# Set-up phase reordered: first x load ahead of the small operands, the A-power chain and D/C transposes started two x-transpose steps later, and x loads 4 and 5 issued earlier on the sync queue

A Trainium2 kernel in raw Bass, reviewed for correctness before it was run.

## The reference

~~~python
import numpy as np
import jax
import jax.numpy as jnp
def _softmax(x, axis=-1):
    return jax.nn.softmax(x, axis=axis)
def _gelu(x):
    return jax.nn.gelu(x, approximate=True)
def _silu(x):
    return jax.nn.silu(x)
def _sigmoid(x):
    return jax.nn.sigmoid(x)
def _layernorm(x, axis=-1, eps=1e-05):
    m = jnp.mean(x, axis=axis, keepdims=True)
    v = jnp.var(x, axis=axis, keepdims=True)
    return (x - m) / jnp.sqrt(v + eps)
def _scatter_add(tgt, idx, src, axis=0):
    return tgt.at[idx].add(src)
def _segment_sum(src, seg, n):
    return jax.ops.segment_sum(src, seg, n)
kernel_name = 'mk_seq_postln_d1_jaxref_r4_c0add1'
def setup_inputs(seed: int=0):
    np.random.seed(seed)
    _w = jnp.asarray
    def _L0_attn_setup():
        import jax, jax.numpy as jnp
        import numpy as np
        HIDDEN = 256
        STATE = 16
        BATCH = 4
        SEQ = 1024
        LN_EPS = 1e-05
        key = jax.random.key(seed)
        k_x, k_a, k_b, k_c, k_d = jax.random.split(key, 5)
        x = jax.random.normal(k_x, (BATCH, SEQ, HIDDEN), dtype=jnp.float32)
        A = jax.random.normal(k_a, (STATE, STATE), dtype=jnp.float32) * 0.1
        B = jax.random.normal(k_b, (STATE, HIDDEN), dtype=jnp.float32) * 0.1
        C = jax.random.normal(k_c, (HIDDEN, STATE), dtype=jnp.float32) * 0.1
        D = jax.random.normal(k_d, (HIDDEN, HIDDEN), dtype=jnp.float32) * 0.1
        gamma = jnp.ones((HIDDEN,), dtype=jnp.float32)
        beta = jnp.zeros((HIDDEN,), dtype=jnp.float32)
        return {'x': x, 'A': A, 'B': B, 'C': C, 'D': D, 'gamma': gamma, 'beta': beta}
    _L0_attn_in = _L0_attn_setup()
    def _L0_ffn_setup():
        import jax, jax.numpy as jnp
        import numpy as np
        BLOCK = 16
        _GRID = jnp.array([0.0, 0.5, 1.0, 1.5, 2.0, 3.0, 4.0, 6.0], dtype=jnp.float32)
        _MID = jnp.array([0.25, 0.75, 1.25, 1.75, 2.5, 3.5, 5.0], dtype=jnp.float32)
        def fp4_quant_dequant(x):
            shape = x.shape
            xb = x.reshape(shape[:-1] + (shape[-1] // BLOCK, BLOCK))
            scale = jnp.max(jnp.abs(xb), axis=-1, keepdims=True) / 6.0
            scale = jnp.maximum(scale, jnp.float32(1e-12))
            xn = xb / scale
            idx = jnp.searchsorted(_MID, jnp.abs(xn))
            q = _GRID[idx] * jnp.sign(xn) * scale
            return q.reshape(shape)
        def fp4_linear(x, w):
            xq = fp4_quant_dequant(x)
            wq = fp4_quant_dequant(w)
            return jnp.einsum('bsk,nk->bsn', xq, wq)
        key = jax.random.key(seed)
        k1, k2, k3, k4 = jax.random.split(key, 4)
        H, I = (256, 704)
        x = jax.random.normal(k1, (4, 1024, H), dtype=jnp.float32)
        w_gate = jax.random.normal(k2, (I, H), dtype=jnp.float32) * 0.02
        w_up = jax.random.normal(k3, (I, H), dtype=jnp.float32) * 0.02
        w_down = jax.random.normal(k4, (H, I), dtype=jnp.float32) * 0.02
        return {'x': x, 'w_gate': w_gate, 'w_up': w_up, 'w_down': w_down}
    _L0_ffn_in = _L0_ffn_setup()
    _d = {'L0_attn_x': _L0_attn_in['x'], 'L0_attn_A': _L0_attn_in['A'], 'L0_attn_B': _L0_attn_in['B'], 'L0_attn_C': _L0_attn_in['C'], 'L0_attn_D': _L0_attn_in['D'], 'L0_attn_gamma': _L0_attn_in['gamma'], 'L0_attn_beta': _L0_attn_in['beta'], 'L0_ffn_w_gate': _L0_ffn_in['w_gate'], 'L0_ffn_w_up': _L0_ffn_in['w_up'], 'L0_ffn_w_down': _L0_ffn_in['w_down']}
    _x0 = _d['L0_attn_x']
    _d['L0_attn_x'] = jax.random.normal(jax.random.fold_in(jax.random.key(seed), 1), (4, 2048, 256), dtype=_x0.dtype)
    del _x0
    return _d
def reference(L0_attn_x, L0_attn_A, L0_attn_B, L0_attn_C, L0_attn_D, L0_attn_gamma, L0_attn_beta, L0_ffn_w_gate, L0_ffn_w_up, L0_ffn_w_down):
    def _L0_attn_ref(x, A, B, C, D, gamma, beta):
        import jax, jax.numpy as jnp
        import numpy as np
        HIDDEN = 256
        STATE = 16
        BATCH = 4
        SEQ = 1024
        LN_EPS = 1e-05
        xB = jnp.einsum('bsh,nh->bsn', x, B)
        xD = jnp.einsum('bsh,oh->bso', x, D)
        def step(state, xb_t):
            state = state @ A.T + xb_t
            return (state, state)
        init = jnp.zeros((x.shape[0], A.shape[0]), dtype=x.dtype)
        _, states = jax.lax.scan(step, init, jnp.swapaxes(xB, 0, 1))
        states = jnp.swapaxes(states, 0, 1)
        out = jnp.einsum('bsn,hn->bsh', states, C) + xD
        mu = jnp.mean(out, axis=-1, keepdims=True)
        var = jnp.mean(jnp.square(out - mu), axis=-1, keepdims=True)
        out = (out - mu) * jax.lax.rsqrt(var + LN_EPS) * gamma + beta
        return out
    def _L0_ffn_ref(x, w_gate, w_up, w_down):
        import jax, jax.numpy as jnp
        import numpy as np
        BLOCK = 16
        _GRID = jnp.array([0.0, 0.5, 1.0, 1.5, 2.0, 3.0, 4.0, 6.0], dtype=jnp.float32)
        _MID = jnp.array([0.25, 0.75, 1.25, 1.75, 2.5, 3.5, 5.0], dtype=jnp.float32)
        def fp4_quant_dequant(x):
            shape = x.shape
            xb = x.reshape(shape[:-1] + (shape[-1] // BLOCK, BLOCK))
            scale = jnp.max(jnp.abs(xb), axis=-1, keepdims=True) / 6.0
            scale = jnp.maximum(scale, jnp.float32(1e-12))
            xn = xb / scale
            idx = jnp.searchsorted(_MID, jnp.abs(xn))
            q = _GRID[idx] * jnp.sign(xn) * scale
            return q.reshape(shape)
        def fp4_linear(x, w):
            xq = fp4_quant_dequant(x)
            wq = fp4_quant_dequant(w)
            return jnp.einsum('bsk,nk->bsn', xq, wq)
        gate = fp4_linear(x, w_gate)
        y = fp4_linear(x, w_up)
        h = jax.nn.silu(gate) * y
        return fp4_linear(h, w_down)
    x = L0_attn_x
    x = _layernorm(x + _L0_attn_ref(x, L0_attn_A, L0_attn_B, L0_attn_C, L0_attn_D, L0_attn_gamma, L0_attn_beta), axis=-1)
    x = _layernorm(x + _L0_ffn_ref(x, L0_ffn_w_gate, L0_ffn_w_up, L0_ffn_w_down), axis=-1)
    return x
_drawn_inputs = setup_inputs
def setup_inputs(seed=0):
    import zlib
    import numpy as np
    out = dict(_drawn_inputs(seed))
    spreads = {'L0_attn_gamma': (1.0, 0.2), 'L0_attn_beta': (0.0, 0.1)}
    factors = {}
    for name, (base, spread) in spreads.items():
        noise = np.random.default_rng([zlib.crc32(name.encode()), seed]).standard_normal(out[name].shape)
        drawn = base * np.exp(spread * noise) if base else spread * noise
        out[name] = jnp.asarray(drawn.astype(out[name].dtype))
    for name, factor in factors.items():
        out[name] = (out[name] * factor).astype(out[name].dtype)
    return out
~~~

## The kernel before

This version passed the check below.

Parts that the change does not touch are left out, as marked.

~~~python
from contextlib import ExitStack
import concourse.bass as bass
from concourse import mybir
F32 = mybir.dt.float32
F32R = mybir.dt.float32r
ALU = mybir.AluOpType
ACT = mybir.ActivationFunctionType
AX_X = mybir.AxisListType.X
P = 128
CHUNK = 8
SUPER = 8
BLOCK = 16
LN_EPS = 1e-5
MAGIC = float(2 ** 22)
LEAST = 1.25 * MAGIC
MIN_SCALE = 1e-12
SIXTH = 1.0 / 6.0
SIXTH_UP = (1.0 + 2.0 ** -22) / 6.0
def ssm_fp4_ffn(nc, x, A, B, C, D, gamma, beta, w_gate, w_up, w_down, out):
    BATCH, SEQ, H = x.shape
    N = A.shape[0]
    FF = w_gate.shape[0]
    KH = H // P
    HALVES = BATCH * SEQ // (P * CHUNK)
    TILES = HALVES * CHUNK
    CHUNKS = BATCH * SEQ // CHUNK
    CPB = SEQ // CHUNK
    SPB = CPB // SUPER
    SUPERS = BATCH * SPB
    ROUNDS = SPB.bit_length() - 1
    LOG_C = CHUNK.bit_length() - 1
    LOG_S = SUPER.bit_length() - 1
    SQUARES = LOG_C + LOG_S + ROUNDS
    PAIRS = CHUNKS // 512
    BPP = BATCH // PAIRS
    HB = H // BLOCK
    FB = FF // BLOCK
    FH = FF // 2
    GU = 2 * FF
    KD = [(0, 128), (128, 128), (256, 128), (384, 128), (512, 96), (608, 96)]
    KDA = 4
    NKD = len(KD)
    assert CHUNK * N == P and SUPER == CHUNK and SUPERS == P and H == 2 * P and FF == 704 and PAIRS == 2 and 2 * GU // P == 22
    WG_ROWS = GU // P
    W_COLS = WG_ROWS * H + KH * FF
    W_PIECES = [(0, 3 * H), (3 * H, 3 * H), (6 * H, 3 * H), (9 * H, 2 * H),
                (WG_ROWS * H, FF), (WG_ROWS * H + FF, FF)]
    W_GROUPS = [(0, "gu", 0, 2), (1, "gu", 2, 2), (1, "gu", 4, 2), (2, "gu", 6, 2), (2, "gu", 8, 1),
                (3, "gu", 9, 2), (4, "dA", 0, 0), (4, "dB", 0, 0), (5, "dA", 1, 0), (5, "dB", 1, 0)]
    STATES_AFTER = {11: 0, 19: 1}
    GROUPS_FROM = max(STATES_AFTER)
    CHAIN_FROM = GROUPS_FROM + 2
    LINKS = ROUNDS + 4
    ABS_AFTER = {9: (0,), 11: (1, 2), 15: (3,), 19: (4, 5)}
    PART_FROM = 4 * (HALVES - KH)
    FILL_STATES = {-1: range(0, 4), 0: range(4, CHUNK)}
    FILL_CHAIN = {1: (0, 1, 2, 3), 2: (4, 5, 6, 7), 3: (8,)}
    RING = 4
    with ExitStack() as ctx:
        def sb(name, shape, dt=F32):
            return ctx.enter_context(nc.sbuf_tensor(name, shape, dt))
        def bank(name):
            return ctx.enter_context(nc.psum_tensor(name, [P, 512], F32))
        def sem(name):
            return ctx.enter_context(nc.semaphore(name))
        ident = sb("ident", [P, P])
        negIdent = sb("negIdent", [P, P], F32R)
        neg_half = sb("neg_half", [P, 1])
        eps = sb("eps", [P, 1])
        gamma_b = sb("gamma_b", [P, H])
        beta_b = sb("beta_b", [P, H])
        dHi = sb("dHi", [P, KH, H], F32R)
# ... lines 73 to 80 left out
        statesLo = sb("statesLo", [P, CHUNKS], F32R)
        dRaw = sb("dRaw", [P, KH, H])
        cRaw = sb("cRaw", [P, KH, N])
        aRaw = sb("aRaw", [N, N])
        bRaw = sb("bRaw", [N, H])
        csum = sb("csum", [P, 4])
        power = sb("power", [N, 2 * SQUARES, N])
        qRev = sb("qRev", [N, CHUNK + 1, N])
        gPad = sb("gPad", [P, KH, 2 * P - N])
        sRev = sb("sRev", [N, 2 * SUPER, N])
        fLast = sb("fLast", [N, CHUNKS])
        carry = sb("carry", [N, BATCH, SPB + 1])
# ... lines 93 to 95 left out
        wM = scratch[:, W_COLS:2 * W_COLS]
        xRaw = scratch[:, 2 * W_COLS:].rearrange("p (b k) -> p b k", b=2)
        wAm = sb("wAm", [P, 3, W_COLS // BLOCK])
        used = [0]
# ... lines 100 to 120 left out
        tLo = sb("tLo", [P, 2, KH, P], F32R)
        qPad = htHi[:, :, 0:SUPER // 2, :].bitcast(F32)
        cHi = xtHi[0:N, 0, :, :].rearrange("p c k -> p (c k)")
        cLo = xtLo[0:N, 0, :, :].rearrange("p c k -> p (c k)")
# ... lines 125 to 135 left out
        yb = bank("yb")
        db = bank("db")
        ta = bank("ta")
        tb = bank("tb")
        wbanks = [ta, tb, gate[1]]
        fBank = [gate[0], db]
        chainBank = [up[0], ta]
        s_small = sem("s_small"); s_bcast = sem("s_bcast")
        s_wload = [sem(f"s_wload{q}") for q in range(4)]
        s_xload = [sem("s_xload0"), sem("s_xload1")]
        s_const = sem("s_const"); s_qpad0 = sem("s_qpad0"); s_qpad = sem("s_qpad"); s_cstack = sem("s_cstack")
        s_dT = sem("s_dT"); s_dDone = sem("s_dDone")
        s_pw = sem("s_pw"); s_pwc = sem("s_pwc"); s_g = sem("s_g"); s_gc = sem("s_gc")
        s_xt = sem("s_xt"); s_xtc = sem("s_xtc")
        s_loc = sem("s_loc"); s_last = sem("s_last"); s_neg = sem("s_neg")
        s_link = [sem("s_link0"), sem("s_link1")]; s_linkc = [sem("s_linkc0"), sem("s_linkc1")]
# ... lines 152 to 175 left out
        dve_own = [0]
        x_v = x.rearrange("b (h p t) d -> (b h) p t d", p=P, t=CHUNK)
        out_v = out.rearrange("b (h p t) d -> (b h) p t d", p=P, t=CHUNK)
        def blocks(ap):
# ... lines 180 to 182 left out
        PEELED = 2
        def run(eng, ops, after={}):
# ... lines 185 to 189 left out
            for h in range(PEELED):
                for i in range(CHUNK):
                    step(h, i, False)
                    for extra in after.get(CHUNK * h + i, ()):
                        extra()
            with eng.Fori(PEELED, HALVES) as h:
                for i in range(CHUNK):
                    step(h, i, True)
            for i in range(last):
                step(HALVES, i, False)
        def done(h, m):
            return h * CHUNK + (m + 1)
        def done_dma(h, m):
            return h * (16 * CHUNK // RING) + 16 * (m // RING + 1)
        def w_target(g, low):
            _, what, k, n = W_GROUPS[g]
            src = wbanks[g % 3]
            if what == "gu":
                dst = (wguLo if low else wguHi)[:, :, k * P:(k + n) * P].rearrange("p c (r k) -> p r c k", k=P)
                return dst, src[:, 0:n * KH * P].rearrange("p (r c k) -> p r c k", r=n, c=KH)
            w = wdLo if low else wdHi
            if what == "dA":
                return w[:, 0:KDA, k * P:(k + 1) * P], src[:, :].rearrange("p (c k) -> p c k", k=P)
            return w[0:96, KDA:, k * P:(k + 1) * P], src[0:96, 0:2 * P].rearrange("p (c k) -> p c k", k=P)
        def as_f32(ap):
            return ap.bitcast(F32)
        SPP = SUPERS // PAIRS
        def last_chunks(p, c):
            cols = fLast[:, p * SPP * SUPER:(p + 1) * SPP * SUPER]
            return cols.rearrange("p (b s c) -> p b s c", b=BPP, c=SUPER)[:, :, :, c]
        def by_batch(ap):
            return ap.rearrange("p (b s) -> p b s", b=BPP)
        block = ctx.enter_context(nc.Block())
        @block.sync
        def _(sp):
            with nc.allow_non_contiguous_dma("small operands"):
                sp.dma_start(aRaw[:, :], A).then_inc(s_small, 16)
                sp.dma_start(bRaw[:, :], B).then_inc(s_small, 16)
                sp.dma_start(cRaw[:, :, :], C.rearrange("(k p) n -> p k n", p=P)).then_inc(s_small, 16)
                sp.dma_start(dRaw[:, :, :], D.rearrange("(k p) d -> p k d", p=P)).then_inc(s_small, 16)
            def load_x(h):
                if h >= 2:
                    sp.wait_ge(s_xt, 4 * (h - 1))
                sp.dma_start(xRaw[:, h % 2, :], x_v[h].rearrange("p t d -> p (t d)")).then_inc(s_xload[h % 2], 16)
            load_x(0)
            load_x(1)
            wg = wX[:, 0:WG_ROWS * H].rearrange("p (r k) -> p r k", k=H)
            full = FF // P
            part = FF - full * P
            rows3 = W_PIECES[0][1] // H
            def gate_rows(a, b):
                return w_gate[a * P:b * P, :].rearrange("(r p) k -> p r k", p=P)
            sp.dma_start(wg[:, 0:rows3, :], gate_rows(0, rows3)).then_inc(s_wload[0], 16)
            sp.dma_start(wg[:, rows3:full, :], gate_rows(rows3, full)).then_inc(s_wload[1], 16)
            sp.dma_start(wg[0:part, full, :], w_gate[full * P:FF, :]).then_inc(s_wload[1], 16)
            sp.dma_start(wg[part:P, full, :], w_up[0:P - part, :]).then_inc(s_wload[1], 16)
            load_x(2)
            sp.dma_start(wg[:, full + 1:WG_ROWS, :],
                         w_up[P - part:FF, :].rearrange("(r p) k -> p r k", p=P)).then_inc(s_wload[2], 16)
            load_x(3)
            sp.dma_start(wX[:, WG_ROWS * H:].rearrange("p (r k) -> p r k", k=FF),
                         w_down.rearrange("(r p) k -> p r k", p=P)).then_inc(s_wload[3], 16)
            sp.dma_start(gamma_b[:, :], gamma.unsqueeze(0).to_broadcast([P, H])).then_inc(s_bcast, 16)
            sp.dma_start(beta_b[:, :], beta.unsqueeze(0).to_broadcast([P, H])).then_inc(s_bcast, 16)
            sp.wait_ge(s_dDone, 2)
            for q, part_ in enumerate((cHi, cLo, cHi)):
                sp.dma_start(as_f32(cStack[N * q:N * q + N, :]), as_f32(part_)).then_inc(s_cstack, 16)
            sp.wait_ge(s_qpad0, 1)
            sp.wait_ge(s_gc, KH)
            for c in range(SUPER):
                r = SUPER - 1 - c
                sp.dma_start(qPad[N * r:N * r + N, c // 4, c % 4, :],
                             qRev[:, 0:CHUNK, :].rearrange("p a n -> p (a n)")).then_inc(s_qpad, 16)
            for h in range(4, HALVES):
                load_x(h)
            def load_columns(h, m):
                j, r = m % CHUNK, m % RING
                cols = bass.ds((h + m // CHUNK) * P, P)
                sp.dma_start(xtTile[:, r, :, :], xT[:, j, :, cols]).then_inc(s_ldt[r], 16)
            def load_states(h, m):
                j, r = m % CHUNK, m % RING
                cols = bass.ds((h + m // CHUNK) * P, P)
                rows = slice(N * (CHUNK - 1 - j), N * (CHUNK - j))
                for q, part_ in enumerate((statesHi, statesHi, statesLo)):
                    sp.dma_start(as_f32(stTile[N * q:N * q + N, r, :]), as_f32(part_[rows, cols])).then_inc(s_ld[r], 16)
            sp.wait_ge(s_xtc, 4)
            for tile in range(RING):
                load_columns(0, tile)
            sp.wait_ge(s_states, 1)
            load_states(0, 0)
            sp.wait_ge(s_xt, 4 * HALVES)
            sp.wait_ge(s_wlo, len(W_GROUPS))
            def load(h, m):
                j, r = m % CHUNK, m % RING
                tile = h * CHUNK + m
# ... lines 285 to 290 left out
                if not isinstance(tile, int) or tile >= 1:
                    load_states(h, m)
                sp.dma_start(xTile[:, r, :], x_v[h + m // CHUNK, :, j, :]).then_inc(s_ldx[r], 16)
            def store(h, m):
                j, r = m % CHUNK, m % RING
# ... lines 296 to 301 left out
        def _(pool):
            nc.gpsimd.memset(ident[:, :], 0.0).then_inc(s_const, 1)
            nc.gpsimd.memset(neg_half[:, :], -0.5)
            nc.gpsimd.memset(eps[:, :], LN_EPS)
            nc.gpsimd.memset(gPad[:, :, P:], 0.0)
            nc.gpsimd.memset(carry[:, :, 0:1], 0.0)
            nc.gpsimd.memset(sRev[:, SUPER + 1:, :], 0.0)
            pool.wait_ge(s_const, 1)
            nc.gpsimd.affine_select(out=ident[:, :], in_=ident[:, :], compare_op=ALU.not_equal, fill=1.0,
                                    base=0, pattern=[[-1, P]], channel_multiplier=1).then_inc(s_const, 1)
            nc.gpsimd.memset(qPad, 0.0).then_inc(s_qpad0, 1)
# ... lines 313 to 379 left out
        @block.scalar
        def _(act):
            def power_copy(k, dst, cols):
                act.wait_ge(s_pw, k)
                nc.scalar.copy(dst, up[0][0:N, cols[0]:cols[1]].rearrange("p (a n) -> p a n", n=N)).then_inc(s_pwc, 1)
            def powers(e):
                if e == 0:
                    power_copy(1, power[:, 1:2, :], (0, N))
                    power_copy(1, qRev[:, CHUNK - 1:CHUNK, :], (0, N))
                    return
                power_copy(e + 1, power[:, 2 * e:2 * e + 2, :], (0, 2 * N))
                if e == LOG_C:
                    power_copy(e + 1, sRev[:, SUPER - 1:SUPER, :], (N, 2 * N))
                if e <= LOG_C + LOG_S:
                    rev, e0 = (qRev, e) if e <= LOG_C else (sRev, e - LOG_C)
                    n_new = 2 ** (e0 - 1)
                    power_copy(e + 1, rev[:, CHUNK - 2 ** e0:CHUNK - n_new, :], (2 * N, (2 + n_new) * N))
            def g_copy():
                for c in range(KH):
                    act.wait_ge(s_g, c + 1)
                    nc.scalar.copy(gPad[:, c, 0:P], gate[c][:, 0:P]).then_inc(s_gc, 1)
            act.wait_ge(s_small, 64)
            act.wait_ge(s_const, 2)
            nc.scalar.copy(power[:, 0, :], aRaw[:, :]).then_inc(s_pwc, 1)
            nc.scalar.copy(qRev[:, CHUNK, :], ident[0:N, 0:N]).then_inc(s_pwc, 1)
            nc.scalar.copy(sRev[:, SUPER, :], ident[0:N, 0:N]).then_inc(s_pwc, 1)
            def xt_copy(u):
                h, t = u // 4, 2 * (u % 4)
                act.wait_ge(s_xt, u + 1)
                src = [yb, up[1]][u % 2][:, :].rearrange("p (t c k) -> p t c k", t=2, c=KH)
                nc.scalar.copy(xT[:, t:t + 2, :, h * P:(h + 1) * P], src).then_inc(s_xtc, 1)
            def w_abs(k):
                at, n = W_PIECES[k]
                act.wait_ge(s_wxn, k + 1)
                nc.scalar.activation(wM[:, at:at + n], wX[:, at:at + n], ACT.Abs, scale=MAGIC).then_inc(s_wm, 1)
            def w_hi(g):
                act.wait_ge(s_wt, g + 1)
                dst, src = w_target(g, 0)
                nc.scalar.copy(dst, src).then_inc(s_whi, 1)
            def last_states(p):
                act.wait_ge(s_loc, BPP * (p + 1))
                nc.scalar.copy(fLast[:, p * 512:(p + 1) * 512], fBank[p][0:N, :]).then_inc(s_last, 1)
            def states_hi(p):
                act.wait_ge(s_st_ps, p + 1)
                nc.scalar.copy(statesHi[:, p * 512:(p + 1) * 512], fBank[p][:, :]).then_inc(s_sthi, 1)
            for u in range(4 * HALVES):
                xt_copy(u)
                if u < SQUARES:
                    powers(u)
                if u == LOG_C:
                    g_copy()
                for k in ABS_AFTER.get(u, ()):
                    w_abs(k)
                if 0 <= u - GROUPS_FROM < len(W_GROUPS):
                    w_hi(u - GROUPS_FROM)
                if u == GROUPS_FROM:
                    last_states(0)
                if u - CHAIN_FROM == LINKS:
                    states_hi(0)
            act.wait_ge(s_wlo, len(W_GROUPS))
            def mean_square(h, m):
                j = m % CHUNK
                act.wait_ge(s_y, done(h, m))
                nc.scalar.activation(junk, yb[:, 0:H], ACT.Square, scale=1.0 / 16.0,
                                     accum_out=ms1[:, j:j + 1]).then_inc(s_sq1, 1)
            def plus_eps(src, dst, scale, ready, signal):
                def op(h, m):
                    j = m % CHUNK
                    act.wait_ge(ready, done(h, m))
                    nc.scalar.activation(dst[:, j:j + 1], src[:, j:j + 1], ACT.Identity, bias=eps[:, :],
                                         scale=scale).then_inc(signal, 1)
                return op
            def neg_mean(src, dst, ready, signal):
                def op(h, m):
                    j = m % CHUNK
                    act.wait_ge(ready, done(h, m))
                    nc.scalar.mul(dst[:, j:j + 1], src[:, j:j + 1], -1.0 / H).then_inc(signal, 1)
                return op
            def spread(buf, ring, mean, dst, ready, signal):
                def op(h, m):
                    j = m % CHUNK
                    act.wait_ge(ready, done(h, m))
                    nc.scalar.activation(junk, buf[:, m % ring, :], ACT.Square, bias=mean[:, j:j + 1],
                                         accum_out=dst[:, j:j + 1]).then_inc(signal, 1)
                return op
            def x_abs(h, m):
                act.wait_ge(s_xnx, done(h, m))
                nc.scalar.activation(xm[:, m % 2, :], xq[:, m % 2, :], ACT.Abs, scale=MAGIC).then_inc(s_mx, 1)
            def t_hi(h, m):
                r = m % RING
                act.wait_ge(s_ldt[r], done_dma(h, m))
                nc.scalar.copy(tHi[:, m % 2, :, :], xtTile[:, r, :, :]).then_inc(s_thi, 1)
            def x_hi(h, m):
                act.wait_ge(s_tx, done(h, m))
                nc.scalar.copy(xtHi[:, m % 2, :, :].rearrange("p c k -> p (c k)"), tb[:, 0:H]).then_inc(s_xhi, 1)
            def silu_half(a):
                def op(h, m):
                    act.wait_ge(s_gate[a], done(h, m))
                    nc.scalar.activation(silu[:, m % 2, a * FH:(a + 1) * FH], gate[a][:, 0:FH],
                                         ACT.Silu).then_inc(s_silu[a], 1)
                return op
            def h_abs(h, m):
                act.wait_ge(s_xnh, done(h, m))
                nc.scalar.activation(hm[:, m % 2, :], hx[:, m % 2, :], ACT.Abs, scale=MAGIC).then_inc(s_mh, 1)
            def h_hi_a(h, m):
                act.wait_ge(s_ta, done(h, m))
                nc.scalar.copy(htHi[:, m % 2, 0:KDA, :].rearrange("p c k -> p (c k)"), ta[:, :]).then_inc(s_hia, 1)
            def h_hi_b(h, m):
                act.wait_ge(s_tb, done(h, m))
                nc.scalar.copy(htHi[0:96, m % 2, KDA:, :].rearrange("p c k -> p (c k)"),
                               tb[0:96, 0:2 * P]).then_inc(s_hib, 1)
            def h_lo_b(h, m):
                act.wait_ge(s_sub, done(h, m))
                nc.scalar.copy(htLo[0:96, m % 2, KDA:, :].rearrange("p c k -> p (c k)"),
                               tb[0:96, 0:2 * P]).then_inc(s_lob, 1)
            ve1 = plus_eps(ms1, ve1t, 1.0, s_sq1, s_ve1)
# ... lines 496 to 500 left out
            sq3 = spread(x1, CHUNK, nm3t, ss3, s_nm3, s_sq3)
            run(act, [(h_lo_b, 6), (nm2, 2), (silu_half(1), 4), (sq2, 2), (ve2, 2), (x_hi, 3),
                      (mean_square, 1), (ve1, 1), (t_hi, 0), (silu_half(0), 3), (nm3, 6), (h_hi_a, 5),
                      (x_abs, 2), (sq3, 6), (ve3, 6), (h_hi_b, 5), (h_abs, 4)],
                {1: (lambda: last_states(1),), 4: (lambda: states_hi(1),)})
        @block.vector
        def _(dve):
# ... lines 508 to 511 left out
            dve.wait_ge(s_const, 2)
            nc.vector.tensor_scalar(negIdent[:, :], ident[:, :], -1.0, None, ALU.mult).then_inc(s_neg, 1)
            dve.wait_ge(s_dT, 1)
            own(nc.vector.tensor_reduce(csum[:, 0:KH], db[:, :].rearrange("p (c k) -> p c k", c=KH), AX_X, ALU.add))
            own(nc.vector.tensor_scalar(csum[:, KH:2 * KH], csum[:, 0:KH], -1.0 / H, None, ALU.mult))
            for c in range(KH):
                bias = csum[:, KH + c:KH + c + 1]
                own(nc.vector.tensor_scalar(dHi[:, c, :], db[:, c * H:(c + 1) * H], bias, None, ALU.add))
                ins = nc.vector.scalar_tensor_tensor(out=dLo[:, c, :], in0=db[:, c * H:(c + 1) * H], scalar=bias,
                                                     in1=as_f32(dHi[:, c, :]), op0=ALU.add, op1=ALU.subtract)
            ins.then_inc(s_dDone, 1)
            dve.wait_ge(s_dT, 2)
            own(nc.vector.tensor_reduce(csum[0:N, 0:1], ta[0:N, 0:H], AX_X, ALU.add))
            own(nc.vector.tensor_scalar(csum[0:N, 1:2], csum[0:N, 0:1], -1.0 / H, None, ALU.mult))
            own(nc.vector.tensor_scalar(cHi, ta[0:N, 0:H], csum[0:N, 1:2], None, ALU.add))
            nc.vector.scalar_tensor_tensor(out=cLo, in0=ta[0:N, 0:H], scalar=csum[0:N, 1:2], in1=as_f32(cHi),
                                           op0=ALU.add, op1=ALU.subtract).then_inc(s_dDone, 1)
            def w_scales(k):
# ... lines 530 to 551 left out
            def link(p, k):
# ... lines 553 to 558 left out
                elif k == 1:
                    dve.wait_ge(s_last, p + 1)
                    ins = nc.vector.tensor_tensor(mine[:, :, 1:], by_batch(bank_[0:N, 0:SPP]),
                                                  last_chunks(p, SUPER - 1), ALU.add)
                elif k < ROUNDS + 2:
                    d = 2 ** (k - 2)
# ... lines 565 to 574 left out
            for k in range(len(W_PIECES) + 1):
                if k < len(W_PIECES):
                    w_scales(k)
                if k >= 1:
                    w_round(k - 1)
            for u in range(GROUPS_FROM, 4 * HALVES):
                if u - GROUPS_FROM < len(W_GROUPS):
                    w_lo(u - GROUPS_FROM)
# ... lines 583 to 655 left out
                dve.wait_ge(s_hsum, done(h, m))
                nc.vector.scalar_tensor_tensor(out=mg, in0=mg, scalar=LEAST, in1=v, op0=ALU.max,
                                               op1=ALU.subtract, reverse1=True).then_inc(s_gh, 1)
            def h_lo_a(h, m):
                dve.wait_ge(s_hia, done(h, m))
                nc.vector.tensor_tensor(htLo[:, m % 2, 0:KDA, :].rearrange("p c k -> p (c k)"), ta[:, :],
                                        as_f32(htHi[:, m % 2, 0:KDA, :]).rearrange("p c k -> p (c k)"),
                                        ALU.subtract).then_inc(s_loa, 1)
            def add_x1(h, m):
                j = m % CHUNK
                dve.wait_ge(s_dn, done(h, m))
                nc.vector.scalar_tensor_tensor(out=x1[:, j, :], in0=db[:, 0:H], scalar=1.0, in1=x1[:, j, :],
                                               op0=ALU.mult, op1=ALU.add,
                                               accum_out=sum3[:, j:j + 1]).then_inc(s_r, 1)
            run(dve, [(x_max, 2), (h_scale, 4), (x_scale, 2), (add_x1, 6), (x_recip, 2), (h_recip, 4),
                      (scale_gamma, 1), (t_lo, 0), (add_x, 1), (x_sum, 2), (times_up(0), 3), (x_grid, 2),
                      (h_lo_a, 5), (h_sum, 4), (times_up(1), 3), (h_grid, 4), (x_lo, 2), (h_max, 3)],
                {**{step_: [lambda k=k: link(1, k) for k in ks if k < LINKS - 1] for step_, ks in FILL_CHAIN.items()},
                 max(FILL_CHAIN) + 1: [lambda: states_lo(1)]})
        @block.tensor
        def _(pe):
            pe.wait_ge(s_small, 64)
            pe.wait_ge(s_const, 2)
            for c in range(KH):
                for k in range(KH):
                    ins = nc.tensor.transpose(db[:, c * H + k * P:c * H + (k + 1) * P],
                                              dRaw[:, k, c * P:(c + 1) * P], ident[:, :])
            ins.then_inc(s_dT, 1)
            for k in range(KH):
                ins = nc.tensor.transpose(ta[0:N, k * P:(k + 1) * P], cRaw[:, k, :], ident[:, :])
            ins.then_inc(s_dT, 1)
            def pw(e):
                return power[:, 2 * e, :]
            def pwT(e):
                return power[:, 2 * e + 1, :]
            copies = [3]
            def powers(e):
                pe.wait_ge(s_pwc, copies[0])
                if e == 0:
                    nc.tensor.transpose(up[0][0:N, 0:N], aRaw[:, :], ident[0:N, 0:N]).then_inc(s_pw, 1)
                    copies[0] += 2
                    return
                nc.tensor.matmul(up[0][0:N, 0:N], pwT(e - 1), pw(e - 1), start=True, stop=True)
                ins = nc.tensor.matmul(up[0][0:N, N:2 * N], pw(e - 1), pwT(e - 1), start=True, stop=True)
                copies[0] += 1
                if e == LOG_C:
                    copies[0] += 1
                if e <= LOG_C + LOG_S:
                    rev, e0 = (qRev, e) if e <= LOG_C else (sRev, e - LOG_C)
                    n_new = 2 ** (e0 - 1)
                    ins = nc.tensor.matmul(up[0][0:N, 2 * N:(2 + n_new) * N], pw(e - 1),
                                           rev[:, CHUNK - n_new:CHUNK, :].rearrange("p a n -> p (a n)"),
                                           start=True, stop=True)
                    copies[0] += 1
                ins.then_inc(s_pw, 1)
            def g_products():
                pe.wait_ge(s_pwc, copies[0])
                for c in range(KH):
                    nc.tensor.matmul(gate[c][:, 0:P], bRaw[:, c * P:(c + 1) * P],
                                     qRev[:, 1:CHUNK + 1, :].rearrange("p a n -> p (a n)"),
                                     start=True, stop=True).then_inc(s_g, 1)
            def x_transposes(u):
                h, t = u // 4, 2 * (u % 4)
                if t == 0:
                    pe.wait_ge(s_xload[h % 2], 16 * (h // 2 + 1))
                if u >= 2:
                    pe.wait_ge(s_xtc, u - 1)
                to = [yb, up[1]][u % 2]
                for q in range(2 * KH):
                    ins = nc.tensor.transpose(to[:, q * P:(q + 1) * P],
                                              xRaw[:, h % 2, (t * KH + q) * P:(t * KH + q + 1) * P], ident[:, :])
                ins.then_inc(s_xt, 1)
            def w_transposes(g):
                piece, what, k, n = W_GROUPS[g]
# ... lines 730 to 733 left out
                if what == "gu":
                    for q in range(n * KH):
                        at = k * H + q * P
                        ins = nc.tensor.transpose(to[:, q * P:(q + 1) * P], wM[:, at:at + P], ident[:, :])
                else:
                    for q, (row, rows) in enumerate(KD[:KDA] if what == "dA" else KD[KDA:]):
                        at = WG_ROWS * H + k * FF + row
                        ins = nc.tensor.transpose(to[0:rows, q * P:(q + 1) * P], wM[:, at:at + rows], ident[:, :])
                ins.then_inc(s_wt, 1)
            def chunk_states(b, positions=range(CHUNK)):
                pe.wait_ge(s_gc, KH)
                pe.wait_ge(s_xtc, 4 * KH * (b + 1))
                for t in positions:
                    for c in range(KH):
                        ins = nc.tensor.matmul(fBank[b // BPP][:, b % BPP * CPB:(b % BPP + 1) * CPB],
                                               gPad[:, c, N * t:N * t + P], xT[:, t, c, b * CPB:(b + 1) * CPB],
                                               start=(b % BPP == 0 and t == 0 and c == 0),
# ... lines 751 to 755 left out
            def link(p, k):
                to = chainBank[p]
                mine = carry[:, p * BPP:(p + 1) * BPP, :]
                if k == 0:
                    pe.wait_ge(s_last, p + 1)
                    pe.wait_ge(s_pwc, copies[0])
                    for c in range(SUPER - 1):
                        ins = nc.tensor.matmul(to[:, 0:SPP], flat(sRev[:, 2 + c:2 + c + SUPER, :]), last_chunks(p, c),
                                               start=(c == 0), stop=(c == SUPER - 2))
                    ins.then_inc(s_link[p], 1)
                    return
                pe.wait_ge(s_linkc[p], k)
                if k == 1:
                    nc.tensor.matmul(to[0:N, 0:SPP], pwT(LOG_C), enter[0:N, p * SPP:(p + 1) * SPP],
                                     start=True, stop=True).then_inc(s_link[p], 1)
                elif k < ROUNDS + 2:
                    nc.tensor.matmul(to[0:N, 0:SPP], pwT(LOG_C + LOG_S + k - 2), mine[:, :, 1:],
                                     start=True, stop=True).then_inc(s_link[p], 1)
                elif k == ROUNDS + 2:
                    nc.tensor.matmul(to[:, 0:SPP], flat(sRev[:, 1:1 + SUPER, :]), mine[:, :, 0:SPB],
                                     start=True, stop=True).then_inc(s_link[p], 1)
                else:
                    pe.wait_ge(s_qpad, 16 * SUPER)
                    cols = fBank[p][:, :].rearrange("p (s c) -> p s c", c=SUPER)
                    for c in range(SUPER):
                        ins = nc.tensor.matmul(cols[:, :, c], qPad[:, c // 4, c % 4, :], enter[:, p * SPP:(p + 1) * SPP],
                                               start=False, stop=True, skip_group_check=True)
                    ins.then_inc(s_st_ps, 1)
            for u in range(4 * HALVES):
                x_transposes(u)
                if u < SQUARES:
                    powers(u)
                if u == LOG_C:
                    g_products()
                if u in STATES_AFTER:
                    chunk_states(STATES_AFTER[u])
                if u == GROUPS_FROM:
                    pe.wait_ge(s_dDone, 2)
                if 0 <= u - GROUPS_FROM < len(W_GROUPS):
                    w_transposes(u - GROUPS_FROM)
                if 0 <= u - CHAIN_FROM < LINKS:
                    link(0, u - CHAIN_FROM)
                if 0 <= u - PART_FROM < CHUNK:
                    chunk_states(2, (u - PART_FROM,))
            pe.wait_ge(s_xtc, 4 * HALVES)
            pe.wait_ge(s_states, 1)
            pe.wait_ge(s_wlo, len(W_GROUPS))
            pe.wait_ge(s_cstack, 48)
            pe.wait_ge(s_neg, 1)
            def split_products(to, terms, first=True):
                passes = [(l, r) for (lh, ll), (rh, rl) in terms for l, r in ((lh, rh), (lh, rl), (ll, rh))]
                for q, (l, r) in enumerate(passes):
                    ins = nc.tensor.matmul(to, l, r, start=(first and q == 0), stop=(q == len(passes) - 1))
                return ins
            def layer(h, m):
# ... lines 811 to 814 left out
                if not isinstance(tile, int) or tile >= 1:
                    pe.wait_ge(s_u, done(h, m - 1))
                nc.tensor.matmul(yb[:, 0:H], stTile[:, r, :], cStack[:, :], start=True, stop=False)
                split_products(yb[:, 0:H], [((tHi[:, m % 2, c, :], tLo[:, m % 2, c, :]), (dHi[:, c, :], dLo[:, c, :]))
                                            for c in range(KH)], first=False).then_inc(s_y, 1)
            def x_turn(h, m):
# ... lines 821 to 826 left out
                for c in range(KH):
                    ins = nc.tensor.transpose(tb[:, c * P:(c + 1) * P], xm[:, m % 2, c * P:(c + 1) * P], ident[:, :])
                ins.then_inc(s_tx, 1)
            def ffn_up(banks, weights_at, ready, signal, a):
# ... lines 831 to 840 left out
            def h_turn_a(h, m):
# ... lines 842 to 847 left out
                for q, (row, rows) in enumerate(KD[:KDA]):
                    ins = nc.tensor.transpose(ta[0:rows, q * P:(q + 1) * P], hm[:, m % 2, row:row + rows], ident[:, :])
                ins.then_inc(s_ta, 1)
            def h_turn_b(h, m):
# ... lines 852 to 858 left out
                for q, (row, rows) in enumerate(KD[KDA:]):
                    ins = nc.tensor.matmul(tb[0:rows, q * P:(q + 1) * P], hm[:, m % 2, row:row + rows], ident[:, :],
                                           is_transpose=True, start=(q == 0), stop=True, skip_group_check=True)
                ins.then_inc(s_tb, 1)
            def h_minus_hi(h, m):
                pe.wait_ge(s_hib, done(h, m))
                nc.tensor.matmul(tb[0:96, 0:2 * P], negIdent[0:96, 0:96],
                                 htHi[0:96, m % 2, KDA:, :].rearrange("p c k -> p (c k)"),
                                 start=False, stop=True, skip_group_check=True).then_inc(s_sub, 1)
            def ffn_down(h, m):
# ... lines 869 to 873 left out
                else:
                    pe.wait_ge(s_states, PAIRS)
                split_products(db[:, 0:H],
                               [((htHi[0:rows, m % 2, q, :], htLo[0:rows, m % 2, q, :]),
                                 (wdHi[0:rows, q, :], wdLo[0:rows, q, :])) for q, (_, rows) in enumerate(KD)]
# ... lines 879 to 885 left out
_INS = ['L0_attn_x', 'L0_attn_A', 'L0_attn_B', 'L0_attn_C', 'L0_attn_D', 'L0_attn_gamma', 'L0_attn_beta',
        'L0_ffn_w_gate', 'L0_ffn_w_up', 'L0_ffn_w_down']
_OUTS = [((4, 2048, 256), 'float32')]
def kernel(**inputs):
# ... lines 890 to 895 left out
    for name in _INS:
        a = _np.ascontiguousarray(inputs[name])
        arrays[f"in_{name}_dram"] = a
        args.append(nc.dram_tensor(f"in_{name}_dram", a.shape, _mybir.dt.from_np(a.dtype), kind="ExternalInput").ap())
    for i, (shape, dtype) in enumerate(_OUTS):
        dt = _mybir.dt.from_np(_np.dtype(dtype))
        args.append(nc.dram_tensor(f"out_{i}_dram", shape, dt, kind="ExternalOutput").ap())
# ... lines 903 to 907 left out
~~~

## The change

The change lets the x transposes start as soon as the first slice of x has arrived, without waiting for A, B, C and D. The small-operand work (D and C transposes, power chain, G products) now starts at step `POWERS_FROM = 2` of the transpose loop on both the tensor and scalar engines. The sync queue issues `load_x(0)` first and places `load_x(4)` and `load_x(5)` between the later set-up loads, so `load_x(4)` is not held behind the `cStack` and `qPad` copies, nor `load_x(5)` behind the `qPad` copies. The arithmetic is meant to stay the same.

~~~diff
--- before.py
+++ after.py
@@ -47,8 +47,9 @@
                 (WG_ROWS * H, FF), (WG_ROWS * H + FF, FF)]
     W_GROUPS = [(0, "gu", 0, 2), (1, "gu", 2, 2), (1, "gu", 4, 2), (2, "gu", 6, 2), (2, "gu", 8, 1),
                 (3, "gu", 9, 2), (4, "dA", 0, 0), (4, "dB", 0, 0), (5, "dA", 1, 0), (5, "dB", 1, 0)]
     STATES_AFTER = {11: 0, 19: 1}
+    POWERS_FROM = 2
     GROUPS_FROM = max(STATES_AFTER)
     CHAIN_FROM = GROUPS_FROM + 2
     LINKS = ROUNDS + 4
     ABS_AFTER = {9: (0,), 11: (1, 2), 15: (3,), 19: (4, 5)}
@@ -221,18 +222,18 @@
             return ap.rearrange("p (b s) -> p b s", b=BPP)
         block = ctx.enter_context(nc.Block())
         @block.sync
         def _(sp):
+            def load_x(h):
+                if h >= 2:
+                    sp.wait_ge(s_xt, 4 * (h - 1))
+                sp.dma_start(xRaw[:, h % 2, :], x_v[h].rearrange("p t d -> p (t d)")).then_inc(s_xload[h % 2], 16)
+            load_x(0)
             with nc.allow_non_contiguous_dma("small operands"):
                 sp.dma_start(aRaw[:, :], A).then_inc(s_small, 16)
                 sp.dma_start(bRaw[:, :], B).then_inc(s_small, 16)
                 sp.dma_start(cRaw[:, :, :], C.rearrange("(k p) n -> p k n", p=P)).then_inc(s_small, 16)
                 sp.dma_start(dRaw[:, :, :], D.rearrange("(k p) d -> p k d", p=P)).then_inc(s_small, 16)
-            def load_x(h):
-                if h >= 2:
-                    sp.wait_ge(s_xt, 4 * (h - 1))
-                sp.dma_start(xRaw[:, h % 2, :], x_v[h].rearrange("p t d -> p (t d)")).then_inc(s_xload[h % 2], 16)
-            load_x(0)
             load_x(1)
             wg = wX[:, 0:WG_ROWS * H].rearrange("p (r k) -> p r k", k=H)
             full = FF // P
             part = FF - full * P
@@ -248,20 +249,22 @@
                          w_up[P - part:FF, :].rearrange("(r p) k -> p r k", p=P)).then_inc(s_wload[2], 16)
             load_x(3)
             sp.dma_start(wX[:, WG_ROWS * H:].rearrange("p (r k) -> p r k", k=FF),
                          w_down.rearrange("(r p) k -> p r k", p=P)).then_inc(s_wload[3], 16)
+            load_x(4)
             sp.dma_start(gamma_b[:, :], gamma.unsqueeze(0).to_broadcast([P, H])).then_inc(s_bcast, 16)
             sp.dma_start(beta_b[:, :], beta.unsqueeze(0).to_broadcast([P, H])).then_inc(s_bcast, 16)
             sp.wait_ge(s_dDone, 2)
             for q, part_ in enumerate((cHi, cLo, cHi)):
                 sp.dma_start(as_f32(cStack[N * q:N * q + N, :]), as_f32(part_)).then_inc(s_cstack, 16)
+            load_x(5)
             sp.wait_ge(s_qpad0, 1)
             sp.wait_ge(s_gc, KH)
             for c in range(SUPER):
                 r = SUPER - 1 - c
                 sp.dma_start(qPad[N * r:N * r + N, c // 4, c % 4, :],
                              qRev[:, 0:CHUNK, :].rearrange("p a n -> p (a n)")).then_inc(s_qpad, 16)
-            for h in range(4, HALVES):
+            for h in range(6, HALVES):
                 load_x(h)
             def load_columns(h, m):
                 j, r = m % CHUNK, m % RING
                 cols = bass.ds((h + m // CHUNK) * P, P)
@@ -397,13 +400,9 @@
             def g_copy():
                 for c in range(KH):
                     act.wait_ge(s_g, c + 1)
                     nc.scalar.copy(gPad[:, c, 0:P], gate[c][:, 0:P]).then_inc(s_gc, 1)
-            act.wait_ge(s_small, 64)
             act.wait_ge(s_const, 2)
-            nc.scalar.copy(power[:, 0, :], aRaw[:, :]).then_inc(s_pwc, 1)
-            nc.scalar.copy(qRev[:, CHUNK, :], ident[0:N, 0:N]).then_inc(s_pwc, 1)
-            nc.scalar.copy(sRev[:, SUPER, :], ident[0:N, 0:N]).then_inc(s_pwc, 1)
             def xt_copy(u):
                 h, t = u // 4, 2 * (u % 4)
                 act.wait_ge(s_xt, u + 1)
                 src = [yb, up[1]][u % 2][:, :].rearrange("p (t c k) -> p t c k", t=2, c=KH)
@@ -423,11 +422,16 @@
                 act.wait_ge(s_st_ps, p + 1)
                 nc.scalar.copy(statesHi[:, p * 512:(p + 1) * 512], fBank[p][:, :]).then_inc(s_sthi, 1)
             for u in range(4 * HALVES):
                 xt_copy(u)
-                if u < SQUARES:
-                    powers(u)
-                if u == LOG_C:
+                if u == POWERS_FROM:
+                    act.wait_ge(s_small, 64)
+                    nc.scalar.copy(power[:, 0, :], aRaw[:, :]).then_inc(s_pwc, 1)
+                    nc.scalar.copy(qRev[:, CHUNK, :], ident[0:N, 0:N]).then_inc(s_pwc, 1)
+                    nc.scalar.copy(sRev[:, SUPER, :], ident[0:N, 0:N]).then_inc(s_pwc, 1)
+                if 0 <= u - POWERS_FROM < SQUARES:
+                    powers(u - POWERS_FROM)
+                if u - POWERS_FROM == LOG_C:
                     g_copy()
                 for k in ABS_AFTER.get(u, ()):
                     w_abs(k)
                 if 0 <= u - GROUPS_FROM < len(W_GROUPS):
@@ -673,18 +677,18 @@
                 {**{step_: [lambda k=k: link(1, k) for k in ks if k < LINKS - 1] for step_, ks in FILL_CHAIN.items()},
                  max(FILL_CHAIN) + 1: [lambda: states_lo(1)]})
         @block.tensor
         def _(pe):
-            pe.wait_ge(s_small, 64)
             pe.wait_ge(s_const, 2)
-            for c in range(KH):
+            def d_and_c():
+                for c in range(KH):
+                    for k in range(KH):
+                        ins = nc.tensor.transpose(db[:, c * H + k * P:c * H + (k + 1) * P],
+                                                  dRaw[:, k, c * P:(c + 1) * P], ident[:, :])
+                ins.then_inc(s_dT, 1)
                 for k in range(KH):
-                    ins = nc.tensor.transpose(db[:, c * H + k * P:c * H + (k + 1) * P],
-                                              dRaw[:, k, c * P:(c + 1) * P], ident[:, :])
-            ins.then_inc(s_dT, 1)
-            for k in range(KH):
-                ins = nc.tensor.transpose(ta[0:N, k * P:(k + 1) * P], cRaw[:, k, :], ident[:, :])
-            ins.then_inc(s_dT, 1)
+                    ins = nc.tensor.transpose(ta[0:N, k * P:(k + 1) * P], cRaw[:, k, :], ident[:, :])
+                ins.then_inc(s_dT, 1)
             def pw(e):
                 return power[:, 2 * e, :]
             def pwT(e):
                 return power[:, 2 * e + 1, :]
@@ -782,11 +786,14 @@
                                                start=False, stop=True, skip_group_check=True)
                     ins.then_inc(s_st_ps, 1)
             for u in range(4 * HALVES):
                 x_transposes(u)
-                if u < SQUARES:
-                    powers(u)
-                if u == LOG_C:
+                if u == POWERS_FROM:
+                    pe.wait_ge(s_small, 64)
+                    d_and_c()
+                if 0 <= u - POWERS_FROM < SQUARES:
+                    powers(u - POWERS_FROM)
+                if u - POWERS_FROM == LOG_C:
                     g_products()
                 if u in STATES_AFTER:
                     chunk_states(STATES_AFTER[u])
                 if u == GROUPS_FROM:
~~~

## The check

The check is the build for the chip, then a run in the instruction-level simulator with its race detector on. The run must end, and the outputs must be finite and agree with the reference within bounds. The ways it can end:

A. it passes
B. a data race: two accesses to the same memory (SBUF, PSUM or DRAM) that nothing orders, a PSUM bank conflict among them
C. a semaphore race: a wait that different increments can meet, or an increment or clear that is not ordered with a wait and can change what the wait sees
D. deadlock or hang: instructions wait on each other for ever, whether the build finds the cycle, the simulator stops, or the run times out
E. NaN or inf turns up in an output or on the way
F. wrong values: finite, but they differ from the reference by more than the check allows
G. a read of memory that was never written or still holds another tile's data, or an access out of bounds
H. the build refuses the kernel: no space, an operand or instruction that the hardware rules do not allow, or a check of the builder such as low-precision accumulation
I. the chip stops the program with an error

## The review, before the run

Constants: HALVES = 8, so u runs 0..31. SQUARES = 11, LOG_C = 3, LINKS = 9, GROUPS_FROM = 19 and CHAIN_FROM = 21. Powers now occupy u = 2..12, and the G products and copies fall at u = 5.

**Deadlock through the sync queue (highest risk).** SP is in order, so each earlier `load_x` can block what follows it.
- `load_x(4)` waits `s_xt >= 12`, which is `x_transposes(11)`. That needs `load_x(2)`, already issued, and `s_xtc >= 10`, which is `xt_copy(9)`. PE's `powers(8)` at u=10 needs ACT's `powers(7)` at u=9, which precedes `w_abs(0)` there. This wait therefore needs no weight work and nothing behind it on SP. A DVE or Pool wait on `s_bcast` could not close a cycle here.
- `load_x(5)` waits `s_xt >= 16`, which needs `xt_copy(13)`. ACT must first pass `w_abs(0..2)`, which need weight pieces 0..2. Their loads, `s_wload[0..2]`, are all issued before `load_x(3)`. DVE needs `s_dT` 1 and 2, posted by PE at u=2. `chunk_states(0)` at u=11 needs `s_gc` (u=5) and `s_xtc >= 8`.
- The work behind `load_x(5)` is the `qPad` copies, first needed at `link(0, 8)`, u=29. Loads 6 and 7, needed at u=24 and u=28, wait only for `s_xt` 20 and 24. No cycle appears.

**PE against ACT at u=2.** PE runs `x_transposes(2)` (`s_xtc >= 1`), waits `s_small`, runs `d_and_c()`, then `powers(0)` waits `s_pwc >= 3`. ACT runs `xt_copy(2)` (`s_xt >= 3`, already posted), waits `s_small`, makes its three copies and waits `s_pw >= 1`. At u=5 the order is powers(3), its copies, `g_products`, then `g_copy`. Neither engine waits on a later step of the other.

**Counts.** Both engines use `0 <= u - POWERS_FROM < SQUARES`, so all eleven powers still run. `copies = [3]` still matches the three initial ACT copies, and `link(0, 0)` still waits for the final total.

**xRaw reuse.** `load_x(h)` waits `4 * (h - 1)`, which is the last transpose of h-2 in the same half. For h=4 that is 12 and for h=5 it is 16. Two loads sharing one `s_xload` semaphore are separated by this wait, so increments from different loads cannot meet one PE wait.

**PSUM banks.**
- x transposes use `yb` and `up[1]`, powers use `up[0]`, D uses `db`, C uses `ta`, and G uses `gate[0]` and `gate[1]`. All are distinct.
- `chunk_states(0)` overwrites `gate[0]` after waiting `s_gc`. That also protects `gate[1]` before its use as a weight bank at u=21.
- `ta` is reused at u=19, behind the retained `s_dDone >= 2` wait. `db` is reused at u=24.
- `up[0]` becomes a chain bank at u=21, after powers end at u=12 and after the `s_pwc` wait.
- Start flags in `gate[0]` and `db` are unchanged.

**Reads before data.** Early transposes use only `xRaw` (behind `s_xload`) and `ident` (behind `s_const`). `aRaw`, `bRaw`, `cRaw` and `dRaw` are first read after `wait_ge(s_small, 64)` on each engine that reads them. `sRev`, `gPad` and `carry` memsets precede `s_const` 2 on Pool. The `qPad` copies still follow `s_qpad0` and `s_gc`, and `g_copy` still follows the last `qRev` copy on ACT.

**Aliases.** `cHi`/`cLo` share `xtHi`/`xtLo`, and `qPad` shares `htHi`. Their set-up writers keep the same waits. The moved DMAs write only `xRaw`, which was already loaded alongside those buffers.

**Numerics and build.** Operands, shapes, dtypes and per-chain order are identical. `d_and_c` keeps both `then_inc(s_dT, 1)` calls inside the function. No tensor or semaphore is added.

**Least trust:** `load_x(5)` ahead of the `qPad` copies, because its wait passes through the weight stages, whose Pool and DVE code is partly left out. Nothing shown in those stages needs anything issued after it.

Chances: A 93%, B 2%, C 1%, D 2%, E 0.3%, F 0.7%, G 0.5%, H 0.3%, I 0.2%.

Forecast: A

## The result

The version passed the check.

## Which parts matter

Each of these was run through the same check:

- the change without its part at lines 225 to 234 (from `with nc.allow_non_contiguous_dma("small operands"):`) of the kernel before: passed the check
- the change without its part at lines 401 to 429 (from `act.wait_ge(s_small, 64)`) of the kernel before: passed the check
- the change without its part at lines 677 to 788 (from `pe.wait_ge(s_small, 64)`) of the kernel before: deadlocked ("DeadlockException: Deadlock detected! / simulate(): machine quiescent with 76 timeline(s) still parked — deadlock: /   core 0 I-1156: parked on SemWait { wait: SyncWait { sync_type: semaphore, id: 118, ant_name: Some("s_xt"), wait_mode: sem_ge_imm, wait_value: Some(2), wait_reg: None }, receive_overhead_ns: 8 }")

## Why

**The change moves a coupled pair.** The power chain is a handshake. PE waits `pe.wait_ge(s_pwc, copies[0])` and posts `s_pw`; ACT waits `act.wait_ge(s_pw, k)` and posts `s_pwc`. Both engines are also tied by the x transposes. PE waits `pe.wait_ge(s_xtc, u - 1)` from u = 2, and ACT waits `act.wait_ge(s_xt, u + 1)`.

In the full version both loops use `u - POWERS_FROM`. ACT's three seed copies stand at u = 2, after `xt_copy(2)`. PE reaches `powers(0)` at u = 2, after `x_transposes(2)`, which posts `s_xt` 3. ACT therefore passes `xt_copy(2)` and makes `s_pwc` 3, and PE goes on.

**Without the PE part the run deadlocks.** In code order, PE has `x_transposes(0)`, then `powers(0)` at u = 0, then `x_transposes(1)`. ACT has `xt_copy(0)`, `xt_copy(1)`, `xt_copy(2)`, then the three copies.
- PE posts `s_xt` 1 and stops at `powers(0)`, which needs `s_pwc` 3.
- ACT stops at `xt_copy(1)`, which needs `s_xt` 2, ahead of the copies that raise `s_pwc`.
- PE's `x_transposes(1)`, which posts `s_xt` 2, stands behind `powers(0)`.

The tool's parked wait on `s_xt` with `wait_value: Some(2)` matches `xt_copy(1)`. No other printed wait on `s_xt` asks for 2.

**Without the ACT part the run passes.** ACT then makes the copies before its loop and runs `powers(e)` at u = e, after `xt_copy(e)`. PE runs `powers(e)` at u = e + 2, after `x_transposes(e + 2)`, which needs `s_xtc` e + 1. That is exactly `xt_copy(e)`, already done. The two x-transpose banks give exactly this lead of two steps. By the same count, a PE delay of 3 against an unmoved ACT would deadlock: `x_transposes(3)` needs `xt_copy(1)`, which stands behind ACT's `powers(0)` (not run).

**The SP queue.** SP is in order, so each `load_x` holds up what follows it.
- `load_x(4)` waits for `s_xt` 12. That needs `xt_copy(9)`, which precedes `w_abs(0)` in ACT's u = 9 step.
- `load_x(5)` waits for `s_xt` 16. That needs `xt_copy(13)`, behind `w_abs(0..2)`, whose weight loads are issued earlier on SP.
- Had `load_x(5)` stood before the `s_wload[2]` load, it would have waited on `w_abs(2)`, whose weights came behind it on the same queue (not run).
- Putting the small operands first again passed, so that part is not needed for correctness.

**Deadlines for the later start.** `g_products` moves to u = 5, and `chunk_states(0)` at u = 11 waits for `s_gc`. Powers end at u = 12, and `link(0, 0)` takes `up[0]` at u = 21. The D and C transposes use `db` and `ta` at u = 2, and `ta` is next a weight bank at u = 19, behind `pe.wait_ge(s_dDone, 2)`. A `POWERS_FROM` of 9 would put `g_products` at u = 12, behind the `s_gc` wait on PE itself (not run).

**Buffers.** From h = 2, `load_x(h)` waits for `s_xt` to reach `4 * (h - 1)`, which the last transpose step that reads its `xRaw` half posts. This rule is unchanged by the new places.

**Not settled.** No run left out the part with `load_x(4)` and `load_x(5)`, and no run measures whether the change saves time. Pool, DVE and wait lines that are left out were covered only by the passing check.

## On a chip

The simulator pass does not show whether the earlier x transposes shorten the run on a chip; no timing is shown. The Trainium skill's page on DMA bandwidth and descriptors says that early engine completions of one DMA can fill another's wait on a shared semaphore. In the printed code, `s_small` is waited for at its full total of 64 and loads sharing an `s_xload` are separated by the `s_xt` wait, but these rest on reading the code, not on a chip run.

## The review in hindsight

The forecast was right. The deciding step was the paragraph on PE against ACT at u = 2. It placed ACT's three copies after `xt_copy(2)`, noted that `s_xt >= 3` is "already posted", and matched that to PE's `powers(0)` wait for `s_pwc >= 3`. The run without the PE part deadlocks on the same two semaphores, there at `s_xt` 2 against `s_pwc` 3, so the right handshake was checked.

The SP analysis also holds. It traced `s_xt >= 12` and `s_xt >= 16` back to the copies on ACT and to the weight loads already issued, and the version passed.

One margin was not counted. The review gave its least trust to `load_x(5)`, whose place no run varied. The runs show that the step offset between PE and ACT is a tight place: the ACT part may be left out alone, the PE part may not. The review said "Neither engine waits on a later step of the other", which is correct for the full version. It did not count how far one side may move without the other. The two waits `s_xtc >= u - 1` and `s_xt >= u + 1`, both printed, give that margin: PE may run its power step two steps later than ACT, while ACT's seed copies may not stand behind an `xt_copy` that PE feeds only after its `powers(0)`.

## What to carry to other kernels

When a stage moves to another step of loops that run on two engines, list every handshake between those engines and count how far one may run ahead of the other. Here PE could move two steps later alone, but moving ACT's seed copies and power steps later without PE's deadlocked, because PE waited for the seed copies before feeding the `xt_copy` steps ahead of them. For a load moved forward on an in-order DMA queue, trace its wait back through every engine and confirm that nothing it needs is issued behind it.
